# A change to a kernel

A Trainium2 kernel in Tile for eight cores. Each change is traced through the code before it is run; then its result is given, and at the end why.

## The inputs

From the reference program:

~~~python
kernel_name = 'mk_conv_preact_d1_conv_nchw128_fff1d3'
_drawn_inputs = setup_float32
def setup_float32(seed: int = 0):
    np.random.seed(seed)
    _w = jnp.asarray
    def _rec_inputs():
        import jax
        import jax.numpy as jnp
        _gk = jax.random.key(0)
        x = -0.0003972 + 0.9999 * jax.random.normal(jax.random.fold_in(_gk, 1), (64, 128, 64, 25), jnp.float32)
        return x
    x = _rec_inputs()
    def _L0_conv_setup():
        import jax, jax.numpy as jnp
        import numpy as np
        N_HEAD = 8
        key = jax.random.key(0)
        ks = jax.random.split(key, 5)
        N, C, T, V = (64, 128, 64, 25)
        x = jax.random.normal(ks[0], (N, C, T, V), dtype=jnp.float32)
        Wa = jax.random.normal(ks[1], (C, C), dtype=jnp.float32) * (1.0 / np.sqrt(C))
        ba = jax.random.normal(ks[2], (C,), dtype=jnp.float32) * 0.01
        Wp = jax.random.normal(ks[3], (C, C), dtype=jnp.float32) * (1.0 / np.sqrt(C))
        bp = jax.random.normal(ks[4], (C,), dtype=jnp.float32) * 0.01
        temp = jnp.ones((N_HEAD, 1), dtype=jnp.float32)
        denom_bias = jnp.zeros((N_HEAD, 1, 1), dtype=jnp.float32)
        return {'x': x, 'Wa': Wa, 'ba': ba, 'Wp': Wp, 'bp': bp, 'temp': temp, 'denom_bias': denom_bias}
    _L0_conv_all = _L0_conv_setup()
    _L0_conv_in = {k: v for k, v in _L0_conv_all.items() if k in ('Wa', 'ba', 'Wp', 'bp', 'temp', 'denom_bias', )}
    del _L0_conv_all
    return {
        "x": x,
        "L0_conv_Wa": _L0_conv_in["Wa"],
        "L0_conv_ba": _L0_conv_in["ba"],
        "L0_conv_Wp": _L0_conv_in["Wp"],
        "L0_conv_bp": _L0_conv_in["bp"],
        "L0_conv_temp": _L0_conv_in["temp"],
        "L0_conv_denom_bias": _L0_conv_in["denom_bias"],
    }
def setup_float32(seed=0):
    import zlib
    import numpy as np
    out = dict(_drawn_inputs(seed))
    spreads = {'L0_conv_temp': (1.0, 0.6), 'L0_conv_denom_bias': (0.0, 2.0)}
    factors = {'L0_conv_Wa': 25.622, 'L0_conv_ba': 200.0, 'L0_conv_Wp': 25.876, 'L0_conv_bp': 8.0}
    for name, (base, spread) in spreads.items():
        noise = np.random.default_rng([zlib.crc32(name.encode()), seed]).standard_normal(out[name].shape)
        drawn = base * np.exp(spread * noise) if base else spread * noise
        out[name] = jnp.asarray(drawn.astype(out[name].dtype))
    for name, factor in factors.items():
        out[name] = (out[name] * factor).astype(out[name].dtype)
    return out
def setup_inputs():
    return {k: jnp.asarray(v).astype(jnp.bfloat16) for k, v in setup_float32(0).items()}
~~~

## The kernel

This version passes the check below. Parts that the changes do not touch are left out, as marked.

~~~python
import numpy as np
import ml_dtypes
from concourse import mybir, bass
from concourse.libnrt import PhysicalAddress, get_dma_mask_from_physical, logical_to_physical_core_id
BF = mybir.dt.bfloat16
F32 = mybir.dt.float32
F16 = mybir.dt.float16
A = mybir.AluOpType
AF = mybir.ActivationFunctionType
AX = mybir.AxisListType.X
EPS_DEN = 1e-8
NB = 13
T = 1600
HALF = [(0, 6), (6, 13)]
LO = [0, 768]
LEN = [768, 832]
RING = 3
PERIOD = 232.9
CHOICE = dict(
    xn='20111000', sqA='22012110', evA='11010010', sqB='00221101', evB='11001000', cr='01000001', sq1='11010101',
    q='10010011', prA='11011000', prB='00000000', pr0='10101111', qT='00010000', cr2='11101110', yA='00001000',
    fA='01001000', gA='00000000', yB='01010000', fB='11110000', gB='00100100')
FIRST = dict(
    bn0=621.5, bn1=930.9, bn2=-96.4, bn3=337.2, f0=-10.9, f1=686.7, f2=-103.4, f3=550.2, f4=-628.1, xn=-22.6,
    WA=-548.5, wA=-244.0, sqA=73.4, TA=454.9, evA=-419.5, WB=-431.9, wB=-28.4, sqB=62.9, TB=84.0, evB=-41.4,
    triA=-249.9, sumA=-130.7, sumB=-177.5, split=-132.4, turn=220.9, cr=-145.3, carA=-21.5, triB=-196.9,
    carB=168.3, lnA=102.2, invA=327.9, mulA=657.0, lnB=5.4, invB=-563.0, mulB=215.3, lgA=393.8, lgB=-131.8,
    sq1=361.5, max0=-347.6, max1=180.6, max2=399.6, max3=22.3, e=-434.6, q=74.7, C=-55.7, d=173.9, lnd=8.1,
    prA=246.9, prB=102.1, pr0=442.3, q2=890.9, qt=400.3, qT=-182.2, triA2=-107.1, sumA2=88.0, sumB2=313.1,
    split2=-255.0, turn2=-147.0, cr2=-24.8, carA2=-263.4, triB2=-60.5, carB2=125.2, ldA=20.7, selA=334.9,
    rA=-461.2, yA=5.1, oA=-308.7, fA=-676.5, gA=-20.0, ldB=-189.3, selB=459.8, rB=-637.2, yB=192.3, oB=84.5,
    fB=396.3, gB=848.5, X=42.3, wait=344.4, N=-286.4, XA=247.3, XB=115.0)
LAG = 0.2
class Plan:
    def __init__(self, pools):
        self.jobs, self.names, self.pools = [], {}, dict(pools)
    def add(self, name, engine, time, after, run, take=None, give=None, at=0.0, rank=0.0):
        kind, s = name.rsplit(".", 1)
        options = engine if isinstance(engine, dict) else {engine: time}
        engine = list(options)[int(CHOICE.get(kind, "0" * 8)[int(s)])]
        job = dict(name=name, kind=kind, engine=engine, time=options[engine], run=run, take=take, options=options,
                   give=give, at=at, rank=rank, after=[self.names[a] for a in after if a in self.names], users=[])
        for a in job["after"]:
            a["users"].append(job)
        self.jobs.append(job)
        self.names[name] = job
    def order(self):
        tail = {}
        for job in reversed(self.jobs):
            tail[job["name"]] = job["time"] + max([tail[u["name"]] + LAG for u in job["users"]], default=0.0)
        key = lambda job: job["rank"] + FIRST.get(job["kind"], -tail[job["name"]])
        free = dict(self.pools)
        engine_free = {}
        left = list(self.jobs)
        done, now, placed, gives = {}, 0.0, [], []
        while left:
            for t, kind in [g for g in gives if g[0] <= now]:
                free[kind] += 1
            gives = [g for g in gives if g[0] > now]
            moved, next_time = False, float("inf")
            for job in sorted(left, key=key):
                if any(a["name"] not in done for a in job["after"]):
                    continue
                engine = job["engine"]
                ready = max([job["at"], engine_free.get(engine, 0.0)] + [
                    done[a["name"]][0] + (LAG if done[a["name"]][1] != engine else 0.06) for a in job["after"]])
                if ready > now + 1e-9:
                    next_time = min(next_time, ready)
                    continue
                if job["take"] and not free[job["take"]]:
                    continue
                if job["take"]:
                    free[job["take"]] -= 1
                end = now + job["time"]
                engine_free[engine] = end
                done[job["name"]] = (end, engine)
                if job["give"]:
                    gives.append((end + LAG, job["give"]))
                placed.append((now, job, engine))
                left.remove(job)
                moved = True
                break
            if not moved:
                next_time = min([next_time] + [g[0] for g in gives])
                assert next_time < float("inf"), [job["name"] for job in left[:9]]
                now = next_time
        return placed
def input_shard_spec():
    return {"x": (("core_a", "core_b", "hbm"), None, None, None)}
def blk_tokens(b):
    return (1472, 1600) if b == 12 else (128 * b, 128 * b + 128)
def const_bf16():
    i = np.arange(128)
    eye = np.eye(128)
    tri = (i[:, None] <= i[None, :]).astype(np.float32)
    late = (i[:, None] >= 64).astype(np.float32)
    head = (i[:, None] // 16 == np.arange(8)[None, :]).astype(np.float32)
    cols = [eye, tri, tri * late, np.ones((128, 128)), np.ones((128, 128)) * late, head]
    return np.concatenate(cols, axis=1).astype(ml_dtypes.bfloat16)
def const_carry():
    cm = np.zeros((128, T), np.float32)
    t = np.arange(T)
    for k in range(12):
        cm[k] = cm[32 + k] = t >= 128 * (k + 1)
    return cm.astype(ml_dtypes.bfloat16)
def const_select():
    m = np.zeros((NB + 1, 8, NB, 8, 16), np.float32)
    for b in range(NB):
        for h in range(8):
            m[b, h, b, h] = -1.0
            m[NB, h, b, h] = 1.0
    return m.reshape(112, NB * 128).astype(np.float16)
def const_f32():
    i = np.arange(128)
    eye = np.eye(128)
    avg = (i[:, None] // 4 == i[None, :] // 4) * 0.25
    return np.concatenate([eye, avg, np.ones((128, 128))], axis=1).astype(np.float32)
def kernel(tc, ins, outs):
    nc = tc.nc
    ctx = nc.allow_low_precision(reason="bf16 operands of fp32 accumulations")
    with ctx:
        _kernel(tc, nc, ins, outs)
def _kernel(tc, nc, ins, outs):
    V, S, G, PE = nc.vector, nc.scalar, nc.gpsimd, nc.tensor
# ... lines 125 to 130 left out
    with tc.sbuf_pool(name="const", bufs=1) as cp, \
# ... lines 132 to 136 left out
        xs = [cp.tile([128, T], BF, name=f"x{s}") for s in range(8)]
        land = [lp.tile([128, 7, T], BF, name=f"land{k}") for k in range(RING)]
        cb = cp.tile([128, 5 * 128 + 8], BF, name="cb")
        cf = cp.tile([128, 384], F32, name="cf")
        cm = cp.tile([128, T], BF, name="cm")
        sel = cp.tile([112, NB, 128], F16, name="sel")
        wa_n = cp.tile([128, 128], BF, name="wa_n")
        wp_n = cp.tile([128, 128], BF, name="wp_n")
        vec = cp.tile([128, 2], BF, name="vec")
        tmpb = cp.tile([128, 8], BF, name="tmpb")
# ... lines 147 to 159 left out
        eye, tri, tri12, ones, ones64 = (cb[:, 128 * k:128 * k + 128] for k in range(5))
        eyef, avgf, onesf = (cf[:, 128 * k:128 * k + 128] for k in range(3))
        waT = cp.tile([128, 128], BF, name="waT")
        wpT = cp.tile([128, 128], BF, name="wpT")
        tb = cp.tile([128, 8], BF, name="tb")
        bias = cp.tile([128, 2], F32, name="bias")
        t0 = smp.tile([128, 1024], BF, name="T", tag="s")
        PE.transpose(t0[:, 0:128], wa_n[:], eye)
        PE.transpose(t0[:, 128:256], wp_n[:], eye)
        V.tensor_copy(out=waT[:], in_=t0[:, 0:128])
        V.tensor_scalar(out=wpT[:], in0=t0[:, 128:256], scalar1=-1.0, scalar2=None, op0=A.mult)
        V.tensor_tensor(out=tb[:], in0=tmpb[:], in1=cb[:, 640:648], op=A.mult)
        V.tensor_copy(out=bias[:, 1:2], in_=vec[:, 1:2])
        s0 = smp.tile([128, 512], F32, name="sm", tag="s")
        PE.matmul(s0[:, 0:1], lhsT=waT[:], rhs=vec[:, 1:2], start=True, stop=True)
        V.tensor_tensor(out=bias[:, 0:1], in0=vec[:, 0:1], in1=s0[:, 0:1], op=A.subtract)
        crs = [cp.tile([128, 128], BF, name=f"cr{k}") for k in range(4)]
        hls = [cp.tile([128, 44], BF, name=f"hl{k}") for k in range(4)]
        for c in crs + hls:
            V.memset(c[:], 0.0)
        eyeh = cp.tile([128, 128], F16, name="eyeh")
        V.tensor_copy(out=eyeh[:], in_=eye)
        def copy(engine, out, in_):
            if engine == "act":
                S.activation(out=out, in_=in_, func=AF.Identity)
            else:
                V.tensor_copy(out=out, in_=in_)
        epsb = cp.tile([128, 1], F32, name="epsb")
        V.memset(epsb[:], 1e-5)
        tinyb = cp.tile([128, 1], F32, name="tinyb")
        V.memset(tinyb[:], 1e-18)
        mvs = cp.tile([128, 8, 2], F32, name="mvs")
        rs = cp.tile([128, 2, 8], F32, name="rs")
        qs = [cp.tile([128, NB + 1, 8], F32, name=f"q{k}") for k in range(3)]
        for q in qs:
            V.memset(q[:, NB], 0.0)
        SL = [slice(LO[h], LO[h] + LEN[h]) for h in range(2)]
        ENG = dict(dve=V, pool=G, act=S)
        plan = Plan(dict(big=3, s=2))
        def add_stats(s):
            t = {}
            for k in range(4):
                def run(engine, k=k):
                    if k == 0:
                        t["st"] = wp.tile([128, 4, 6], F32, name="st", bufs=3)
                    V.bn_stats(out=t["st"][:, k], in_=xs[s][:, 400 * k:400 * k + 400])
                    if k == 3:
                        V.bn_aggr(out=mvs[:, s], in_=t["st"][:])
                plan.add(f"bn{k}.{s}", "dve", 0.485 + 0.1 * (k == 3), [f"bn{k - 1}.{s}"] if k else [], run,
                         at=1.4 + 0.3 * k if s == 0 else 4.0 + 1.25 * s, rank=PERIOD * s)
        def add_norm(a, z):
            n = z - a
            mean, var = mvs[:, a:z, 0], mvs[:, a:z, 1]
            t = {}
            def f0(engine):
                m2 = t["m2"] = wp.tile([128, 6], F32, name="m2")
                V.tensor_tensor(out=m2[:, 0:n], in0=mean, in1=mean, op=A.mult)
                V.tensor_tensor(out=var, in0=var, in1=m2[:, 0:n], op=A.add)
            def f1(engine):
                p = t["p"] = smp.tile([128, 512], F32, name="avg", tag="s")
                PE.matmul(p[:, 0:2 * n], lhsT=avgf, rhs=mvs[:, a:z].rearrange("p s k -> p (s k)"),
                          start=True, stop=True)
            def f2(engine):
                m2, g = t["m2"], wp.tile([128, 6, 2], F32, name="g")
                t["g"] = g
                V.tensor_copy(out=g[:, 0:n].rearrange("p s k -> p (s k)"), in_=t["p"][:, 0:2 * n])
                V.tensor_tensor(out=m2[:, 0:n], in0=g[:, 0:n, 0], in1=g[:, 0:n, 0], op=A.mult)
                V.tensor_tensor(out=m2[:, 0:n], in0=g[:, 0:n, 1], in1=m2[:, 0:n], op=A.subtract)
            def f3(engine):
                m2 = t["m2"]
                S.activation(out=m2[:, 0:n], in_=m2[:, 0:n], func=AF.Ln, bias=epsb[:])
                S.activation(out=rs[:, 0, a:z], in_=m2[:, 0:n], func=AF.Exp, scale=-0.5)
            def f4(engine):
                m2, g = t["m2"], t["g"]
                V.tensor_tensor(out=m2[:, 0:n], in0=g[:, 0:n, 0], in1=rs[:, 0, a:z], op=A.mult)
                V.tensor_scalar(out=rs[:, 1, a:z], in0=m2[:, 0:n], scalar1=-1.0, scalar2=bias[:, 1:2],
                                op0=A.mult, op1=A.add)
            last = [f"bn3.{s}" for s in range(a, z)]
            r = PERIOD * a
            plan.add(f"f0.{a}", "dve", 0.33, last, f0, rank=r)
            plan.add(f"f1.{a}", "pe", 0.1, [f"f0.{a}"], f1, take="s", rank=r)
            plan.add(f"f2.{a}", "dve", 0.46, [f"f1.{a}"], f2, give="s", rank=r)
            plan.add(f"f3.{a}", "act", 0.43, [f"f2.{a}"], f3, rank=r)
            for s in range(a, z):
                plan.add(f"f4.{s}", "dve", 0.33 if s == a else 0.001, [f"f3.{a}"], f4 if s == a else lambda engine: None,
                         rank=r)
        def add_sample(s):
            t = {}
            r = PERIOD * s
            b_of = [range(*HALF[h]) for h in range(2)]
            def add(name, engine, time, after, run, **kw):
                plan.add(f"{name}.{s}", engine, time, [a if "." in a else f"{a}.{s}" for a in after], run, rank=r, **kw)
            def before(k, *names):
                return [f"{n}.{s - k}" for n in names]
            def pad(p):
                return [p[:, c0:min(c0 + 512, 1024)] for c0 in (0, 512)]
            def xn(engine):
                t["xn"] = wp.tile([128, T], BF, name="xn", bufs=5)
# ... lines 258 to 261 left out
                    ENG[engine].tensor_scalar(out=t["xn"][:], in0=xs[s][:], scalar1=rs[:, 0, s:s + 1],
                                              scalar2=rs[:, 1, s:s + 1], op0=A.mult, op1=A.add)
            add("xn", dict(pool=1.65, dve=0.65, act=1.6), 0, ["f4"] + before(5, "oA", "oB"), xn)
            def wmat(h):
                def run(engine):
                    p = t["w", h] = bigp.tile([128, 1024], F32, name="big")
                    for c0 in range(0, LEN[h], 512):
                        n = min(512, LEN[h] - c0)
                        a = LO[h] + c0
                        PE.matmul(p[:, c0:c0 + n], lhsT=waT[:], rhs=t["xn"][:, a:a + n], start=True, stop=True)
                return run
            def wout(h):
                def run(engine):
                    if "w" not in t:
                        t["w"] = wp.tile([128, T], BF, name="w", bufs=4)
                    S.activation(out=t["w"][:, SL[h]], in_=t["w", h][:, 0:LEN[h]], func=AF.Identity, bias=bias[:, 0:1])
                return run
            def square(h):
                def run(engine):
                    if "sq" not in t:
                        t["sq"] = wp.tile([128, T], BF, name="sq", bufs=3)
                    w = t["w"][:, SL[h]]
                    if engine == "act":
                        S.activation(out=t["sq"][:, SL[h]], in_=w, func=AF.Square)
                    else:
                        ENG[engine].tensor_tensor(out=t["sq"][:, SL[h]], in0=w, in1=w, op=A.mult)
                return run
            def transposes(h):
                def run(engine):
                    tp = t["T", h] = smp.tile([128, 1024], BF, name="T", tag="s")
                    for b in b_of[h]:
                        a, z = blk_tokens(b)
                        c0 = 128 * (b - HALF[h][0])
                        PE.transpose(tp[:, c0:c0 + 128], t["sq"][:, a:z], eye)
                return run
            def evacuate(h):
                def run(engine):
                    if "sqT" not in t:
                        t["sqT"] = wp.tile([128, NB, 128], BF, name="sqT")
                    b0, b1 = HALF[h]
                    src = t["T", h][:, 0:128 * (b1 - b0)].rearrange("p (b c) -> p b c", c=128)
                    copy(engine, t["sqT"][:, b0:b1], src)
                return run
            for h, H in enumerate("AB"):
                add("W" + H, "pe", 0.42, ["xn"], wmat(h), take="big")
                add("w" + H, "act", (0.79, 0.84)[h], ["W" + H] + before(4, "yA", "yB"), wout(h), give="big")
                add("sq" + H, dict(pool=(1.6, 1.72)[h], dve=(0.47, 0.5)[h], act=(0.84, 0.9)[h]), 0, ["w" + H] + before(3, "mulA", "mulB"),
                    square(h))
                add("T" + H, "pe", 0.44, ["sq" + H], transposes(h), take="s")
                add("ev" + H, dict(dve=(0.47, 0.53)[h], act=(0.69, 0.8)[h]), 0, ["T" + H] + before(2, "triA", "sumB", "triB", "sq1"),
                    evacuate(h), give="s")
            def first_half(key):
                def run(engine):
                    p = t[key, 0] = bigp.tile([128, 1024], F32, name="big")
                    for b in b_of[0]:
                        PE.matmul(p[:, 128 * b:128 * b + 128], lhsT=t[key][:, b], rhs=tri, start=b % 4 == 0, stop=False,
                                  skip_group_check=True)
                return run
            def sums(key, h):
                def run(engine):
                    for b in range(6 * h, 6 * h + 6):
                        PE.matmul(t[key, 0][:, 1008 + b:1009 + b], lhsT=t[key][:, b], rhs=ones[:, 0:1], start=False,
                                  stop=False, skip_group_check=True)
                return run
            def split(key, hl):
                def run(engine):
                    sums = t[key, 0][:, 1008:1020]
                    V.tensor_copy(out=hl[:, 0:12], in_=sums)
                    V.tensor_tensor(out=hl[:, 32:44], in0=sums, in1=hl[:, 0:12], op=A.subtract)
                return run
            def turn_sums(key, hl):
                def run(engine):
                    PE.matmul(t[key, 0][0:44, 768:896], lhsT=hl[:], rhs=eye, start=False, stop=False,
                              skip_group_check=True)
                return run
            def copy_sums(key, cr):
                def run(engine):
                    copy(engine, cr[0:44, :], t[key, 0][0:44, 768:896])
                return run
            def second_half(key):
                def run(engine):
                    p = t[key, 1] = bigp.tile([128, 1024], F32, name="big")
                    for b in b_of[1]:
                        c0 = 128 * (b - 6)
                        w = 64 if b == 12 else 128
                        m = tri12[:, 64:128] if b == 12 else tri
                        PE.matmul(p[:, c0:c0 + w], lhsT=t[key][:, b], rhs=m, start=c0 % 512 == 0, stop=False,
                                  skip_group_check=True)
                return run
            def carry(key, cr, h):
                def run(engine):
                    for c0 in range(0, LEN[h], 512):
                        w = min(512, LEN[h] - c0)
                        PE.matmul(t[key, h][:, c0:c0 + w], lhsT=cr[:], rhs=cm[:, LO[h] + c0:LO[h] + c0 + w],
                                  start=False, stop=True, skip_group_check=True)
                return run
            def add_cumsum(key, u, k, inA, inB):
                add("triA" + u, "pe", 0.4, inA, first_half(key), take="big")
                add("sumA" + u, "pe", 0.16, ["triA" + u], sums(key, 0))
                add("sumB" + u, "pe", 0.16, ["sumA" + u] + inB, sums(key, 1))
                add("split" + u, "dve", 0.3, ["sumB" + u] + before(2, "turn" + u), split(key, hls[k]))
                add("turn" + u, "pe", 0.12, ["split" + u], turn_sums(key, hls[k]))
                add("cr" + u, dict(dve=0.2, act=0.17), 0, ["turn" + u] + before(2, "carA" + u, "carB" + u),
                    copy_sums(key, crs[k]))
                add("carA" + u, "pe", 0.4, ["cr" + u], carry(key, crs[k], 0))
                add("triB" + u, "pe", 0.45, inB, second_half(key), take="big")
                add("carB" + u, "pe", 0.43, ["cr" + u, "triB" + u], carry(key, crs[k], 1))
            add_cumsum("sqT", "", 2 * (s % 2), ["evA"], ["evB"])
            def log(h):
                def run(engine):
                    t["l", h] = wp.tile([128, 832], F32, name="l")
                    S.activation(out=t["l", h][:, 0:LEN[h]], in_=t["sqT", h][:, 0:LEN[h]], func=AF.Ln, bias=tinyb[:])
                return run
            def inverse(h):
                def run(engine):
                    if "ratio" not in t:
                        t["ratio"] = wp.tile([128, T], BF, name="ratio")
                    S.activation(out=t["ratio"][:, SL[h]], in_=t["l", h][:, 0:LEN[h]], func=AF.Exp, scale=-1.0)
                return run
            def ratio(h):
                def run(engine):
                    x = t["ratio"][:, SL[h]]
                    V.tensor_scalar(out=x, in0=x, scalar1=1e12, scalar2=None, op0=A.min)
                    V.tensor_tensor(out=x, in0=x, in1=t["sq"][:, SL[h]], op=A.mult)
                return run
            def logits(h):
                def run(engine):
                    if h == 0:
                        t["sm"] = smp.tile([128, 512], F32, name="sm", tag="s")
                    for b in b_of[h]:
                        a, z = blk_tokens(b)
                        PE.matmul(t["sm"][:, 8 * b:8 * b + 8], lhsT=t["ratio"][:, a:z], rhs=tb[:], start=b == 0,
                                  stop=False, skip_group_check=True)
                return run
            for h, H in enumerate("AB"):
                add("ln" + H, "act", 0.84, ["car" + H], log(h), give="big")
                add("inv" + H, "act", 0.79, ["ln" + H] + before(2, "lgA", "lgB"), inverse(h))
                add("mul" + H, "dve", (0.87, 0.92)[h], ["inv" + H], ratio(h))
            add("lgA", "pe", 0.15, ["mulA", "mulB"], logits(0), take="s")
            add("lgB", "pe", 0.18, ["lgA"], logits(1))
            def plus1(engine):
                t["sq1"] = wp.tile([128, NB, 128], BF, name="sq1")
                ENG[engine].tensor_scalar(out=t["sq1"][:].rearrange("p b c -> p (b c)"),
                                          in0=t["sqT"][:].rearrange("p b c -> p (b c)"),
                                          scalar1=1.0, scalar2=1.0, op0=A.mult, op1=A.add)
            add("sq1", dict(dve=0.5, pool=1.7), 0, ["evA", "evB"] + before(2, "prA", "prB"), plus1)
            def max0(engine):
                t["mx"] = wp.tile([128, 8], BF, name="mx")
                V.tensor_reduce(out=t["mx"][:], in_=t["sm"][:, 0:104].rearrange("p (b h) -> p h b", h=8), axis=AX, op=A.max)
            def max1(engine):
                PE.matmul(t["sm"][0:8, 256:384], lhsT=t["mx"][:], rhs=eye, start=False, stop=False,
                          skip_group_check=True)
            def max2(engine):
                m8 = wp.tile([8, 1], F32, name="m8")
                t["dg"] = wp.tile([8, 8], BF, name="dg")
                V.tensor_reduce(out=m8[:], in_=t["sm"][0:8, 256:384], axis=AX, op=A.max)
                V.tensor_scalar(out=t["dg"][:], in0=eye[0:8, 0:8], scalar1=m8[:], scalar2=-1.0, op0=A.mult, op1=A.mult)
            def max3(engine):
                PE.matmul(t["sm"][:, 0:104].rearrange("p (b h) -> p b h", h=8), lhsT=ones[0:8, :],
                          rhs=t["dg"][:].unsqueeze(1).to_broadcast([8, NB, 8]), start=False, stop=True,
                          skip_group_check=True)
            def expo(engine):
                t["e"] = wp.tile([128, NB, 8], BF, name="e", bufs=3)
                S.activation(out=t["e"][:].rearrange("p b h -> p (b h)"), in_=t["sm"][:, 0:104], func=AF.Exp)
            def copy_q(engine):
                copy(engine, qs[s % 3][:, 0:NB].rearrange("p b h -> p (b h)"), t["sm"][:, 0:104])
            def total_e(engine):
                p = t["C"] = smp.tile([128, 512], F32, name="C", tag="s")
# ... lines 430 to 436 left out
            def denominators(engine):
                c = t["C"][:, 0:112].rearrange("p (b h) -> p b h", h=8)
                t["ez"] = wp.tile([128, 8], F32, name="ez")
                t["d"] = wp.tile([128, 14, 8], F32, name="d")
                V.tensor_scalar(out=t["ez"][:], in0=c[:, 13], scalar1=EPS_DEN, scalar2=None, op0=A.mult)
                V.tensor_tensor(out=t["d"][:], in0=c, in1=t["ez"][:].unsqueeze(1).to_broadcast([128, 14, 8]), op=A.add)
            def log_d(engine):
                S.activation(out=t["d"][:], in_=t["d"][:], func=AF.Ln)
            add("max0", "dve", 0.18, ["lgB"], max0)
            add("max1", "pe", 0.12, ["max0"], max1)
            add("max2", "dve", 0.46, ["max1"], max2)
            add("max3", "pe", 0.06, ["max2"], max3)
            add("e", "act", 0.16, ["max3"] + before(3, "prA", "prB"), expo)
            add("q", dict(dve=0.18, act=0.2), 0, ["max3", "e"] + before(3, "qt"), copy_q, give="s")
            add("C", "pe", 0.69, ["e"], total_e, take="s")
            add("d", "dve", 0.39, ["C"], denominators, give="s")
            add("lnd", "act", 0.19, ["d"], log_d)
            def products(h):
                def run(engine):
                    if "pr" not in t:
                        t["pr"] = wp.tile([128, NB, 128], BF, name="pr")
                    b0, b1 = HALF[h]
                    n = 8 * (b1 - b0)
                    e = t["e"][:, b0:b1].rearrange("p b h -> p (b h)").unsqueeze(2).to_broadcast([128, n, 16])
                    ENG[engine].tensor_tensor(out=t["pr"][:, b0:b1].rearrange("p b (h d) -> p (b h) d", d=16),
                                              in0=t["sq1"][:, b0:b1].rearrange("p b (h d) -> p (b h) d", d=16),
                                              in1=e, op=A.mult)
                return run
            def plus_eps(engine):
                first = t["pr"][0:1, 0].rearrange("p (h d) -> p h d", d=16)
                ENG[engine].tensor_tensor(out=first, in0=first,
                                          in1=t["ez"][0:1].unsqueeze(2).to_broadcast([1, 8, 16]), op=A.add)
            add("prA", dict(pool=1.42, dve=0.87), 0, ["e", "sq1"] + before(2, "triA2", "triB2", "sumB2"), products(0))
            add("prB", dict(pool=1.64, dve=1.0), 0, ["prA"], products(1))
            add("pr0", dict(pool=0.35, dve=0.2), 0, ["prA", "d"], plus_eps)
            def exponent(engine):
                t["q2"] = wp.tile([128, NB + 1, 8], F16, name="q2")
                V.scalar_tensor_tensor(out=t["q2"][:], in0=qs[s % 3][:], scalar=-1000.0, in1=t["d"][:], op0=A.max,
                                       op1=A.add)
            def turn_q(engine):
                t["qt"] = smp.tile([128, 512], F32, name="qt", tag="s")
                PE.matmul(t["qt"][0:112, 0:128], lhsT=t["q2"][:].rearrange("p b h -> p (b h)"), rhs=eyeh[:], start=True,
                          stop=True)
            def copy_qT(engine):
                t["qT"] = wp.tile([112, 128], F16, name="qT")
                copy(engine, t["qT"][:], t["qt"][0:112, 0:128])
# ... lines 483 to 486 left out
            def log_den(h):
                def run(engine):
                    p = t["pr", h][:, 0:LEN[h]]
                    S.activation(out=p, in_=p, func=AF.Ln)
                return run
            def select(h):
                def run(engine):
                    for b in b_of[h]:
                        c0 = 128 * (b - HALF[h][0])
                        n = 64 if b == 12 else 128
                        PE.matmul(t["pr", h][:, c0:c0 + n], lhsT=sel[:, b], rhs=t["qT"][:, 128 - n:128], start=False,
                                  stop=True, skip_group_check=True)
                return run
            def weight(h):
                def run(engine):
                    t["r", h] = wp.tile([128, 832], BF, name="r2")
                    S.activation(out=t["r", h][:, 0:LEN[h]], in_=t["pr", h][:, 0:LEN[h]], func=AF.Exp, scale=-1.0)
                return run
            def value(h):
                def run(engine):
                    if "y" not in t:
                        t["y"] = wp.tile([128, T], BF, name="y")
                    ENG[engine].tensor_tensor(out=t["y"][:, SL[h]], in0=t["r", h][:, 0:LEN[h]], in1=t["w"][:, SL[h]], op=A.mult)
                return run
            def project(h):
                def run(engine):
                    o = t["o", h] = bigp.tile([128, 1024], F32, name="big")
                    for c0 in range(0, LEN[h], 512):
                        n = min(512, LEN[h] - c0)
                        a = LO[h] + c0
                        PE.matmul(o[:, c0:c0 + n], lhsT=eye, rhs=t["xn"][:, a:a + n], start=True, stop=False)
                        PE.matmul(o[:, c0:c0 + n], lhsT=wpT[:], rhs=t["y"][:, a:a + n], start=False, stop=True)
                return run
            def final(h):
                def run(engine):
                    if engine == "act":
                        t["o2", h] = wp.tile([128, 832], BF, name="o2")
                        S.activation(out=t["o2", h][:, 0:LEN[h]], in_=t["o", h][:, 0:LEN[h]], func=AF.Relu)
                    else:
                        V.scalar_tensor_tensor(out=xs[s][:, SL[h]], in0=t["o", h][:, 0:LEN[h]], scalar=0.0,
                                               in1=xs[s][:, SL[h]], op0=A.max, op1=A.add)
                return run
            def residual(h):
                def run(engine):
                    if ("o2", h) in t:
                        x = xs[s][:, SL[h]]
                        ENG[engine].tensor_tensor(out=x, in0=t["o2", h][:, 0:LEN[h]], in1=x, op=A.add)
# ... lines 534 to 548 left out
        def send(cc, s, h):
# ... lines 550 to 553 left out
            for arm in tc.SwitchCoreId([mybir.EngineType.Pool, mybir.EngineType.SP], n=128):
# ... lines 555 to 570 left out
                else:
                    if s >= RING and not h:
                        cc.wait_inc(free[s - RING], count(0, rank), acquire_for_writing=[place[:, rank - 1]],
                                    block_collective=True)
                    cc.remote_dma(place[:, rank - 1, cols], xs[s][:, cols], remote_sem=sems[rank - 1],
# ... lines 576 to 588 left out
~~~

## The check

Each version is built for the chip and then run in the instruction-level simulator with its race detector on. The run must end, and the outputs must be finite and agree with the reference within bounds. A version can fail by a data race, a semaphore race, a deadlock, NaN or inf, wrong values, a read of memory that it has not written, or a refusal by the build. The simulator fills memory that was never written with NaN and refuses most reads of bytes that still belong to an earlier tile. Tile gives a tile its slot at its first write; tiles of one tag take their slots in the order in which the code first writes them, while other ready work may be reordered; a deadlock over slots is found when the kernel is built.

## Change 1, to the kernel above

~~~diff
--- before.py
+++ after.py
@@ -15,40 +15,65 @@
 LO = [0, 768]
 LEN = [768, 832]
 RING = 3
-PERIOD = 232.9
 CHOICE = dict(
-    xn='20111000', sqA='22012110', evA='11010010', sqB='00221101', evB='11001000', cr='01000001', sq1='11010101',
-    q='10010011', prA='11011000', prB='00000000', pr0='10101111', qT='00010000', cr2='11101110', yA='00001000',
-    fA='01001000', gA='00000000', yB='01010000', fB='11110000', gB='00100100')
-FIRST = dict(
-    bn0=621.5, bn1=930.9, bn2=-96.4, bn3=337.2, f0=-10.9, f1=686.7, f2=-103.4, f3=550.2, f4=-628.1, xn=-22.6,
-    WA=-548.5, wA=-244.0, sqA=73.4, TA=454.9, evA=-419.5, WB=-431.9, wB=-28.4, sqB=62.9, TB=84.0, evB=-41.4,
-    triA=-249.9, sumA=-130.7, sumB=-177.5, split=-132.4, turn=220.9, cr=-145.3, carA=-21.5, triB=-196.9,
-    carB=168.3, lnA=102.2, invA=327.9, mulA=657.0, lnB=5.4, invB=-563.0, mulB=215.3, lgA=393.8, lgB=-131.8,
-    sq1=361.5, max0=-347.6, max1=180.6, max2=399.6, max3=22.3, e=-434.6, q=74.7, C=-55.7, d=173.9, lnd=8.1,
-    prA=246.9, prB=102.1, pr0=442.3, q2=890.9, qt=400.3, qT=-182.2, triA2=-107.1, sumA2=88.0, sumB2=313.1,
-    split2=-255.0, turn2=-147.0, cr2=-24.8, carA2=-263.4, triB2=-60.5, carB2=125.2, ldA=20.7, selA=334.9,
-    rA=-461.2, yA=5.1, oA=-308.7, fA=-676.5, gA=-20.0, ldB=-189.3, selB=459.8, rB=-637.2, yB=192.3, oB=84.5,
-    fB=396.3, gB=848.5, X=42.3, wait=344.4, N=-286.4, XA=247.3, XB=115.0)
+    xn='20100001', sqA='00112121', evA='11011010', sqB='20101110', evB='11000000', sumA='01110100',
+    sumB='11010011', cr='11100000', q='11100011', s1A='00111111', s1B='11110000', prA='10100000', prB='00110001',
+    pr0='10000000', qT='00010101', sumA2='00000000', sumB2='00000000', cr2='01111101', yA='01001000',
+    fA='00101000', gA='10110001', yB='01100000', fB='00000000', gB='01001010')
+PLACE = dict(
+    bn0=(0, 8, 11, 17, 23, 29, 38, 47), bn1=(1, 9, 14, 31, 44, 53, 62, 69), bn2=(2, 13, 21, 36, 50, 59, 67, 73),
+    bn3=(3, 15, 27, 41, 55, 64, 70, 81), f0={0: 4, 1: 19, 2: 88}, f1={0: 5, 1: 22, 2: 92}, f2={0: 6, 1: 26, 2: 95},
+    f3={0: 7, 1: 30, 2: 99}, f4=(10, 33, 104, 107, 108, 109, 110, 111), xn=(12, 37, 114, 132, 120, 206, 258, 349),
+    WA=(16, 48, 130, 143, 231, 299, 343, 432), WB=(18, 57, 119, 169, 265, 331, 368, 465),
+    wA=(20, 51, 134, 151, 236, 303, 351, 436), wB=(24, 60, 122, 176, 271, 337, 375, 471),
+    sqA=(25, 56, 141, 159, 241, 309, 369, 442), sqB=(28, 65, 131, 188, 278, 344, 381, 477),
+    TB=(32, 72, 136, 204, 283, 350, 406, 488), TA=(34, 66, 150, 164, 248, 322, 384, 455),
+    evB=(35, 76, 144, 213, 286, 354, 413, 492), evA=(39, 78, 154, 172, 266, 341, 394, 463),
+    triB=(40, 79, 156, 228, 293, 361, 428, 499), s1A=(42, 85, 158, 215, 273, 345, 407, 469),
+    sumB=(43, 83, 167, 230, 296, 365, 430, 502), triA=(45, 86, 162, 198, 277, 357, 403, 476),
+    s1B=(46, 80, 148, 218, 289, 360, 418, 498), sumA=(49, 90, 166, 205, 281, 364, 417, 480),
+    turn=(52, 93, 173, 234, 301, 371, 433, 505), cr=(54, 94, 175, 238, 304, 374, 437, 508),
+    carA=(58, 97, 177, 240, 305, 378, 439, 510), carB=(61, 100, 180, 245, 311, 376, 445, 513),
+    lnA=(63, 102, 181, 244, 310, 385, 443, 514), lnB=(68, 117, 184, 250, 318, 380, 451, 519),
+    invA=(71, 113, 189, 254, 324, 399, 466, 524), invB=(74, 127, 194, 260, 326, 389, 459, 528),
+    mulA=(75, 118, 201, 264, 330, 409, 473, 529), mulB=(77, 137, 208, 272, 336, 404, 468, 533),
+    lgA=(82, 142, 214, 279, 342, 414, 478, 536), lgB=(84, 146, 217, 282, 347, 415, 481, 538),
+    max0=(87, 149, 220, 284, 352, 420, 483, 540), max1=(89, 152, 221, 290, 356, 421, 484, 541),
+    max2=(91, 157, 224, 291, 358, 424, 487, 544), max3=(96, 161, 226, 295, 363, 426, 490, 547),
+    e=(98, 165, 229, 297, 366, 429, 493, 550), prA=(101, 171, 233, 308, 370, 438, 496, 552),
+    C=(103, 174, 235, 302, 373, 435, 501, 553), prB=(105, 179, 239, 317, 379, 447, 503, 559),
+    q=(106, 170, 232, 300, 372, 434, 495, 551), d=(112, 178, 243, 306, 377, 440, 507, 557),
+    lnd=(115, 183, 249, 312, 383, 446, 509, 560), pr0=(116, 187, 246, 316, 388, 444, 512, 561),
+    triA2=(121, 193, 259, 321, 396, 454, 521, 562), triB2=(123, 190, 256, 325, 392, 458, 518, 564),
+    q2=(124, 197, 253, 315, 391, 450, 516, 563), sumA2=(125, 199, 261, 327, 400, 461, 525, 565),
+    qt=(126, 202, 255, 319, 395, 452, 520, 566), sumB2=(128, 195, 263, 329, 397, 462, 522, 567),
+    qT=(129, 212, 270, 334, 401, 457, 523, 568), turn2=(133, 203, 267, 333, 405, 467, 526, 569),
+    cr2=(135, 207, 269, 335, 408, 470, 527, 570), carB2=(138, 210, 275, 339, 411, 474, 530, 572),
+    carA2=(139, 209, 274, 338, 410, 472, 531, 571), ldB=(140, 216, 280, 346, 416, 479, 532, 574),
+    ldA=(145, 211, 276, 340, 412, 475, 534, 573), selB=(147, 223, 287, 353, 423, 486, 535, 577),
+    selA=(153, 219, 285, 348, 419, 482, 539, 575), rB=(155, 225, 292, 359, 425, 489, 537, 578),
+    rA=(160, 222, 288, 355, 422, 485, 542, 576), yB=(163, 237, 298, 367, 431, 497, 543, 581),
+    yA=(168, 227, 294, 362, 427, 491, 546, 579), oA=(182, 242, 307, 387, 441, 494, 548, 580),
+    oB=(185, 251, 314, 382, 449, 506, 545, 582), fA=(186, 247, 313, 393, 448, 500, 555, 583),
+    fB=(191, 257, 323, 386, 456, 511, 549, 584), gA=(192, 252, 320, 398, 453, 504, 556, 585),
+    gB=(196, 262, 328, 390, 460, 515, 554, 587), X={0: 200, 1: 268, 2: 332, 3: 402, 4: 464, 5: 517, 6: 558},
+    XA={7: 586}, XB={7: 588})
 LAG = 0.2
 class Plan:
     def __init__(self, pools):
         self.jobs, self.names, self.pools = [], {}, dict(pools)
-    def add(self, name, engine, time, after, run, take=None, give=None, at=0.0, rank=0.0):
+    def add(self, name, engine, time, after, run, take=None, give=None, at=0.0):
         kind, s = name.rsplit(".", 1)
         options = engine if isinstance(engine, dict) else {engine: time}
         engine = list(options)[int(CHOICE.get(kind, "0" * 8)[int(s)])]
-        job = dict(name=name, kind=kind, engine=engine, time=options[engine], run=run, take=take, options=options,
-                   give=give, at=at, rank=rank, after=[self.names[a] for a in after if a in self.names], users=[])
+        job = dict(name=name, kind=kind, engine=engine, time=options[engine], run=run, take=(take or "").split(), options=options,
+                   give=(give or "").split(), at=at, after=[self.names[a] for a in after if a in self.names], users=[])
         for a in job["after"]:
             a["users"].append(job)
         self.jobs.append(job)
         self.names[name] = job
     def order(self):
-        tail = {}
-        for job in reversed(self.jobs):
-            tail[job["name"]] = job["time"] + max([tail[u["name"]] + LAG for u in job["users"]], default=0.0)
-        key = lambda job: job["rank"] + FIRST.get(job["kind"], -tail[job["name"]])
+        key = lambda job: PLACE[job["kind"]][int(job["name"].rsplit(".", 1)[1])]
         free = dict(self.pools)
         engine_free = {}
         left = list(self.jobs)
@@ -67,15 +92,14 @@
                 if ready > now + 1e-9:
                     next_time = min(next_time, ready)
                     continue
-                if job["take"] and not free[job["take"]]:
+                if not all(free[kind] for kind in job["take"]):
                     continue
-                if job["take"]:
-                    free[job["take"]] -= 1
+                for kind in job["take"]:
+                    free[kind] -= 1
                 end = now + job["time"]
                 engine_free[engine] = end
                 done[job["name"]] = (end, engine)
-                if job["give"]:
-                    gives.append((end + LAG, job["give"]))
+                gives += [(end + LAG, kind) for kind in job["give"]]
                 placed.append((now, job, engine))
                 left.remove(job)
                 moved = True
@@ -101,7 +125,7 @@
     cm = np.zeros((128, T), np.float32)
     t = np.arange(T)
     for k in range(12):
-        cm[k] = cm[32 + k] = t >= 128 * (k + 1)
+        cm[k] = t >= 128 * (k + 1)
     return cm.astype(ml_dtypes.bfloat16)
 def const_select():
     m = np.zeros((NB + 1, 8, NB, 8, 16), np.float32)
@@ -174,8 +198,8 @@
         PE.matmul(s0[:, 0:1], lhsT=waT[:], rhs=vec[:, 1:2], start=True, stop=True)
         V.tensor_tensor(out=bias[:, 0:1], in0=vec[:, 0:1], in1=s0[:, 0:1], op=A.subtract)
         crs = [cp.tile([128, 128], BF, name=f"cr{k}") for k in range(4)]
-        hls = [cp.tile([128, 44], BF, name=f"hl{k}") for k in range(4)]
-        for c in crs + hls:
+        tots = [cp.tile([128, 12], BF, name=f"tot{k}") for k in range(4)]
+        for c in crs:
             V.memset(c[:], 0.0)
         eyeh = cp.tile([128, 128], F16, name="eyeh")
         V.tensor_copy(out=eyeh[:], in_=eye)
@@ -195,18 +219,18 @@
             V.memset(q[:, NB], 0.0)
         SL = [slice(LO[h], LO[h] + LEN[h]) for h in range(2)]
         ENG = dict(dve=V, pool=G, act=S)
-        plan = Plan(dict(big=3, s=2))
+        plan = Plan(dict(big=3, s=2, open=1))
         def add_stats(s):
             t = {}
             for k in range(4):
                 def run(engine, k=k):
                     if k == 0:
-                        t["st"] = wp.tile([128, 4, 6], F32, name="st", bufs=3)
+                        t["st"] = wp.tile([128, 4, 6], F32, name="st", bufs=8)
                     V.bn_stats(out=t["st"][:, k], in_=xs[s][:, 400 * k:400 * k + 400])
                     if k == 3:
                         V.bn_aggr(out=mvs[:, s], in_=t["st"][:])
                 plan.add(f"bn{k}.{s}", "dve", 0.485 + 0.1 * (k == 3), [f"bn{k - 1}.{s}"] if k else [], run,
-                         at=1.4 + 0.3 * k if s == 0 else 4.0 + 1.25 * s, rank=PERIOD * s)
+                         at=1.4 + 0.3 * k if s == 0 else 4.0 + 1.25 * s)
         def add_norm(a, z):
             n = z - a
             mean, var = mvs[:, a:z, 0], mvs[:, a:z, 1]
@@ -235,20 +259,17 @@
                 V.tensor_scalar(out=rs[:, 1, a:z], in0=m2[:, 0:n], scalar1=-1.0, scalar2=bias[:, 1:2],
                                 op0=A.mult, op1=A.add)
             last = [f"bn3.{s}" for s in range(a, z)]
-            r = PERIOD * a
-            plan.add(f"f0.{a}", "dve", 0.33, last, f0, rank=r)
-            plan.add(f"f1.{a}", "pe", 0.1, [f"f0.{a}"], f1, take="s", rank=r)
-            plan.add(f"f2.{a}", "dve", 0.46, [f"f1.{a}"], f2, give="s", rank=r)
-            plan.add(f"f3.{a}", "act", 0.43, [f"f2.{a}"], f3, rank=r)
+            plan.add(f"f0.{a}", "dve", 0.33, last, f0)
+            plan.add(f"f1.{a}", "pe", 0.1, [f"f0.{a}"], f1, take="s")
+            plan.add(f"f2.{a}", "dve", 0.46, [f"f1.{a}"], f2, give="s")
+            plan.add(f"f3.{a}", "act", 0.43, [f"f2.{a}"], f3)
             for s in range(a, z):
-                plan.add(f"f4.{s}", "dve", 0.33 if s == a else 0.001, [f"f3.{a}"], f4 if s == a else lambda engine: None,
-                         rank=r)
+                plan.add(f"f4.{s}", "dve", 0.33 if s == a else 0.001, [f"f3.{a}"], f4 if s == a else lambda engine: None)
         def add_sample(s):
             t = {}
-            r = PERIOD * s
             b_of = [range(*HALF[h]) for h in range(2)]
             def add(name, engine, time, after, run, **kw):
-                plan.add(f"{name}.{s}", engine, time, [a if "." in a else f"{a}.{s}" for a in after], run, rank=r, **kw)
+                plan.add(f"{name}.{s}", engine, time, [a if "." in a else f"{a}.{s}" for a in after], run, **kw)
             def before(k, *names):
                 return [f"{n}.{s - k}" for n in names]
             def pad(p):
@@ -297,7 +318,7 @@
             def evacuate(h):
                 def run(engine):
                     if "sqT" not in t:
-                        t["sqT"] = wp.tile([128, NB, 128], BF, name="sqT")
+                        t["sqT"] = wp.tile([128, NB, 128], BF, name="sqT", bufs=3)
                     b0, b1 = HALF[h]
                     src = t["T", h][:, 0:128 * (b1 - b0)].rearrange("p (b c) -> p b c", c=128)
                     copy(engine, t["sqT"][:, b0:b1], src)
@@ -307,8 +328,8 @@
                 add("w" + H, "act", (0.79, 0.84)[h], ["W" + H] + before(4, "yA", "yB"), wout(h), give="big")
                 add("sq" + H, dict(pool=(1.6, 1.72)[h], dve=(0.47, 0.5)[h], act=(0.84, 0.9)[h]), 0, ["w" + H] + before(3, "mulA", "mulB"),
                     square(h))
-                add("T" + H, "pe", 0.44, ["sq" + H], transposes(h), take="s")
-                add("ev" + H, dict(dve=(0.47, 0.53)[h], act=(0.69, 0.8)[h]), 0, ["T" + H] + before(2, "triA", "sumB", "triB", "sq1"),
+                add("T" + H, "pe", 0.44, ["sq" + H] + before(3, "triA", "triB", "prA", "prB"), transposes(h), take="s")
+                add("ev" + H, dict(dve=(0.47, 0.53)[h], act=(0.69, 0.8)[h]), 0, ["T" + H] + before(3, "triA", "triB", "prA", "prB"),
                     evacuate(h), give="s")
             def first_half(key):
                 def run(engine):
@@ -317,26 +338,20 @@
                         PE.matmul(p[:, 128 * b:128 * b + 128], lhsT=t[key][:, b], rhs=tri, start=b % 4 == 0, stop=False,
                                   skip_group_check=True)
                 return run
-            def sums(key, h):
-                def run(engine):
-                    for b in range(6 * h, 6 * h + 6):
-                        PE.matmul(t[key, 0][:, 1008 + b:1009 + b], lhsT=t[key][:, b], rhs=ones[:, 0:1], start=False,
-                                  stop=False, skip_group_check=True)
-                return run
-            def split(key, hl):
-                def run(engine):
-                    sums = t[key, 0][:, 1008:1020]
-                    V.tensor_copy(out=hl[:, 0:12], in_=sums)
-                    V.tensor_tensor(out=hl[:, 32:44], in0=sums, in1=hl[:, 0:12], op=A.subtract)
-                return run
-            def turn_sums(key, hl):
-                def run(engine):
-                    PE.matmul(t[key, 0][0:44, 768:896], lhsT=hl[:], rhs=eye, start=False, stop=False,
+            def sums(key, tot, h):
+                def run(engine):
+                    n = (6, 6)[h]
+                    src = t[key, h][:, 0:128 * n].rearrange("p (b t) -> p b t", t=128)[:, :, 127]
+                    copy(engine, tot[:, 6 * h:6 * h + n], src)
+                return run
+            def turn_sums(key, tot):
+                def run(engine):
+                    PE.matmul(t[key, 0][0:12, 768:896], lhsT=tot[:], rhs=eye, start=False, stop=False,
                               skip_group_check=True)
                 return run
             def copy_sums(key, cr):
                 def run(engine):
-                    copy(engine, cr[0:44, :], t[key, 0][0:44, 768:896])
+                    copy(engine, cr[0:12, :], t[key, 0][0:12, 768:896])
                 return run
             def second_half(key):
                 def run(engine):
@@ -356,16 +371,16 @@
                                   start=False, stop=True, skip_group_check=True)
                 return run
             def add_cumsum(key, u, k, inA, inB):
-                add("triA" + u, "pe", 0.4, inA, first_half(key), take="big")
-                add("sumA" + u, "pe", 0.16, ["triA" + u], sums(key, 0))
-                add("sumB" + u, "pe", 0.16, ["sumA" + u] + inB, sums(key, 1))
-                add("split" + u, "dve", 0.3, ["sumB" + u] + before(2, "turn" + u), split(key, hls[k]))
-                add("turn" + u, "pe", 0.12, ["split" + u], turn_sums(key, hls[k]))
+                small = dict(dve=0.08, act=0.17)
+                add("triA" + u, "pe", 0.4, inA, first_half(key), take="big open")
+                add("sumA" + u, small, 0, ["triA" + u] + before(2, "turn" + u), sums(key, tots[k], 0))
+                add("triB" + u, "pe", 0.45, inB, second_half(key), take="big", give="open")
+                add("sumB" + u, small, 0, ["triB" + u] + before(2, "turn" + u), sums(key, tots[k], 1))
+                add("turn" + u, "pe", 0.12, ["sumA" + u, "sumB" + u], turn_sums(key, tots[k]))
                 add("cr" + u, dict(dve=0.2, act=0.17), 0, ["turn" + u] + before(2, "carA" + u, "carB" + u),
                     copy_sums(key, crs[k]))
                 add("carA" + u, "pe", 0.4, ["cr" + u], carry(key, crs[k], 0))
-                add("triB" + u, "pe", 0.45, inB, second_half(key), take="big")
-                add("carB" + u, "pe", 0.43, ["cr" + u, "triB" + u], carry(key, crs[k], 1))
+                add("carB" + u, "pe", 0.43, ["cr" + u], carry(key, crs[k], 1))
             add_cumsum("sqT", "", 2 * (s % 2), ["evA"], ["evB"])
             def log(h):
                 def run(engine):
@@ -399,12 +414,6 @@
                 add("mul" + H, "dve", (0.87, 0.92)[h], ["inv" + H], ratio(h))
             add("lgA", "pe", 0.15, ["mulA", "mulB"], logits(0), take="s")
             add("lgB", "pe", 0.18, ["lgA"], logits(1))
-            def plus1(engine):
-                t["sq1"] = wp.tile([128, NB, 128], BF, name="sq1")
-                ENG[engine].tensor_scalar(out=t["sq1"][:].rearrange("p b c -> p (b c)"),
-                                          in0=t["sqT"][:].rearrange("p b c -> p (b c)"),
-                                          scalar1=1.0, scalar2=1.0, op0=A.mult, op1=A.add)
-            add("sq1", dict(dve=0.5, pool=1.7), 0, ["evA", "evB"] + before(2, "prA", "prB"), plus1)
             def max0(engine):
                 t["mx"] = wp.tile([128, 8], BF, name="mx")
                 V.tensor_reduce(out=t["mx"][:], in_=t["sm"][:, 0:104].rearrange("p (b h) -> p h b", h=8), axis=AX, op=A.max)
@@ -451,6 +460,16 @@
             add("C", "pe", 0.69, ["e"], total_e, take="s")
             add("d", "dve", 0.39, ["C"], denominators, give="s")
             add("lnd", "act", 0.19, ["d"], log_d)
+            def plus1(h):
+                def run(engine):
+                    if plan.names[f"pr{'AB'[h]}.{s}"]["engine"] == "pool":
+                        if "sq1" not in t:
+                            t["sq1"] = wp.tile([128, NB, 128], BF, name="sq1")
+                        b0, b1 = HALF[h]
+                        ENG[engine].tensor_scalar(out=t["sq1"][:, b0:b1].rearrange("p b c -> p (b c)"),
+                                                  in0=t["sqT"][:, b0:b1].rearrange("p b c -> p (b c)"),
+                                                  scalar1=1.0, scalar2=1.0, op0=A.mult, op1=A.add)
+                return run
             def products(h):
                 def run(engine):
                     if "pr" not in t:
@@ -458,15 +477,24 @@
                     b0, b1 = HALF[h]
                     n = 8 * (b1 - b0)
                     e = t["e"][:, b0:b1].rearrange("p b h -> p (b h)").unsqueeze(2).to_broadcast([128, n, 16])
-                    ENG[engine].tensor_tensor(out=t["pr"][:, b0:b1].rearrange("p b (h d) -> p (b h) d", d=16),
-                                              in0=t["sq1"][:, b0:b1].rearrange("p b (h d) -> p (b h) d", d=16),
-                                              in1=e, op=A.mult)
+                    out = t["pr"][:, b0:b1].rearrange("p b (h d) -> p (b h) d", d=16)
+                    if engine == "pool":
+                        G.tensor_tensor(out=out, in0=t["sq1"][:, b0:b1].rearrange("p b (h d) -> p (b h) d", d=16),
+                                        in1=e, op=A.mult)
+                    else:
+                        V.scalar_tensor_tensor(out=out, in0=t["sqT"][:, b0:b1].rearrange("p b (h d) -> p (b h) d", d=16),
+                                               scalar=1.0, in1=e, op0=A.add, op1=A.mult)
                 return run
             def plus_eps(engine):
                 first = t["pr"][0:1, 0].rearrange("p (h d) -> p h d", d=16)
                 ENG[engine].tensor_tensor(out=first, in0=first,
                                           in1=t["ez"][0:1].unsqueeze(2).to_broadcast([1, 8, 16]), op=A.add)
-            add("prA", dict(pool=1.42, dve=0.87), 0, ["e", "sq1"] + before(2, "triA2", "triB2", "sumB2"), products(0))
+            engine = {H: ("pool", "dve")[int(CHOICE["pr" + H][s])] for H in "AB"}
+            for h, H in enumerate("AB"):
+                on = engine[H] == "pool"
+                add("s1" + H, dict(dve=0.27 * on, pool=(0.72, 0.83)[h] * on), 0, ["ev" + H] + before(2, "prA", "prB"),
+                    plus1(h))
+            add("prA", dict(pool=1.42, dve=0.87), 0, ["e", "s1A", "s1B"] + before(2, "triA2", "triB2"), products(0))
             add("prB", dict(pool=1.64, dve=1.0), 0, ["prA"], products(1))
             add("pr0", dict(pool=0.35, dve=0.2), 0, ["prA", "d"], plus_eps)
             def exponent(engine):
~~~

### Trace

1. The diff, hunk by hunk.
- `PERIOD` and `FIRST` go; `PLACE` gives a number per job kind and sample; `CHOICE` changes.
- `Plan`: `take`/`give` become lists; `rank` goes; the key is a `PLACE` lookup.
- `const_carry`: rows 32..43 of `cm` become zero.
- `hls` [128,44] become `tots` [128,12] bf16, without memset.
- Pool `open=1`; `st` gets 8 bufs; `sqT` gets 3; `T`/`ev` dependencies change.
- Block sums come from column 127 of the triangular products; the `split` job goes; `turn` and `cr` use 12 rows.
- `plus1` is split into `s1A`/`s1B`, made only for Pool products; VectorE products become one `scalar_tensor_tensor`.

2. Does `PLACE` cover every job? The lookup `PLACE[job["kind"]][int(...)]` raises on a missing kind, where `FIRST.get` had a default. `FIRST` also held `wait` and `N`, which `PLACE` lacks. Count: 71 kinds have eight entries (568); `f0`..`f3` have three each (12); `X` has seven; `XA` and `XB` have one each. That makes 589, and the numbers run 0..588. `f0` keys 0, 1, 2 fit norm groups starting at 0, 1 and 2, the last of six samples, which agrees with `m2` of width 6. Lines 534 to 548 are left out, so a `wait` job cannot be excluded by sight. The gap-free numbering is that of a complete job list, and `FIRST` could hold dead keys.

3. Do the new sums give block totals? `first_half` computes `lhsT=t[key][:, b], rhs=tri`, with `tri[i,j]=1` for i <= j. Column 127 sums all 128 tokens. `sums` with h=0 reads columns 127, 255, ..., 767 of `t[key, 0]`, blocks 0..5, into `tot[:, 0:6]`. With h=1 it reads the same columns of `t[key, 1]`, blocks 6..11, into `tot[:, 6:12]`. Block 12 (64 columns at 768) needs no total, since `cm` has only k = 0..11. For `pr`, `plus_eps` must precede `triA2`, whose call is in left-out, untouched lines; `triA2` reads all of `pr` block 0 as before, and its total now comes from that product.

4. Are all twelve columns of `tot` written before `turn` reads `tot[:]`? `turn` depends on `["sumA" + u, "sumB" + u]`, which write 0:6 and 6:12. No memset is needed. Reuse by sample s of the tile of s-2 waits on `before(2, "turn" + u)`, and Tile tracks the access too.

5. PSUM bits for `turn`. `start=b % 4 == 0` fires for b=0 (bank 0) and b=4 (columns 512..1023, bank 1), on all 128 partitions. Block 5 writes 640:768 without start. Columns 768:896 then have clear bits, so `turn_sums` overwrites in `[0:12, 768:896]`. The Trainium skill's PSUM page says that a matmul without first_mm overwrites where the bit is clear. `copy_sums` reads exactly `[0:12, 768:896]`. The removed columns 1008:1020 are read nowhere printed.

6. Does the mid-group read disturb anything? `sumA` reads banks 0 and 1 of the tile on VectorE or ScalarE while the group has `stop=False`. The PSUM page allows a synchronised read of a partial sum. The next writers of that tile are `turn` and `carA`; `turn` depends on `sumA`, `carA` on `cr`. For the second tile, `carB` depends on `cr`, then `turn`, `sumB`, `triB`, so dropping the explicit `"triB" + u` loses no order. Tile adds the semaphores by bank overlap.

7. Carry. `cr[0:12]` holds totals; rows 12..127 keep zeros from `for c in crs: V.memset`. `cm[k] = t >= 128 * (k + 1)` for 12 rows. For t in block 12, all twelve totals are added; block 0 gets none. The lhsT and rhs span 128 partitions, all written.

8. Precision: what did `split` protect? It carried a residual of the bf16 rounding. Now each total is rounded to bf16, at most 2^-8 relative. All terms are non-negative (squares, or e times sq+1), so the sum of rounded totals is off by at most about 0.4 percent. The inverse is stored in bf16 in `ratio`, and r in bf16 `r2`: the same size of rounding. No cancellation of the totals appears. The bounds of the check are not given as numbers, so some risk stays here.

9. Products. `list(options)` for `dict(pool=..., dve=...)` gives pool at digit 0, and `("pool", "dve")[...]` matches. Sample 0: `prA` digit 1 is dve, `prB` digit 0 is pool. `s1A.0` does nothing; `s1B.0` sees pool and creates `sq1`, writing blocks 6..12; `prB.0` reads blocks 6..12. Sample 1: both are pool, both halves written. Sample 2: both are dve, no `sq1` tile. Sample 7: `prA` pool, `prB` dve, only blocks 0..5 written and read. The dve form computes (sqT + 1.0) * e, equal to the old value with one rounding fewer. Operands are SBUF bf16 with a broadcast in1, as the earlier VectorE product had; an immediate scalar appears also in `exponent`. All start at partition 0.

10. Slots of `sqT` with 3 bufs. Its readers are `triA`, `triB`, `s1A`, `s1B` and VectorE products. `ev` of s waits on `triA`, `triB`, `prA`, `prB` of s-3, and `prA` waits on both `s1` jobs. `T` has the same wait, so it does not hold an `s` slot behind them. `sq1`: `s1` waits for `prA`, `prB` of s-2; skipped samples only reduce use. `pr`: the removed `sumB2` no longer reads it; `triA2`, `triB2` are still waited for.

11. Slots not guarded by names, now that order changes. Tag `l`: `lnA.5`=385, `lnB.5`=380, `invB.5`=389, `invA.5`=399, all before `lnA.6`=443. Sample 1: 102, 117 against `invA.1`=113, with sample 0 done at 74. `r2`: `rB.6`=537, `rA.6`=542, `yB.6`=543, `yA.6`=546, after `yB.5`=497. `d`: `d.2`=243 after `q2.1`=197. `qT.2`=270 after `selB.1`=223. Each fits two slots if the emission follows these numbers.

12. PSUM pools. `triA` takes `big open`; `triB` gives `open` back. Only one cumsum can hold a first tile without its second. Likely the other two of three `big` slots belong to W, o or closed cumsums and drain without another `big`. The planner counts before emission, so each first write follows in code the last reader of the slot it takes. `order` asserts if it sticks; the full trip cannot be run on paper, but `PLACE` reads as a recorded order.

13. Space: `sqT` grows by 3328 bytes, `st` by 480; `tots` is smaller. The visible large tiles come to roughly 195000 bytes at two default bufs, against about 212992 usable, so no close sum is needed. PSUM shapes are unchanged.

14. Sends: `X` order is ascending in `PLACE` (200, 268, ..., 558, 586, 588). `send` is partly left out and unchanged; no new wait enters it.

15. No fault is established. The riskiest new access is the strided read of column 127 by `sumA`/`sumB` inside open groups, closed by `["sumA" + u, "sumB" + u]` ahead of `turn`. Residual risks are the coarser carry and a planner dead end. The forecast is a pass.

Verdict before the run: it passes the check (chance of passing: 86 in 100).

### Result

The version passed the check.

## Why change 1 passed

A near version deadlocked:

~~~text
concourse.bass_interp.DeadlockException: Deadlock detected!
Tile st_279 (needed by I-280, InstBNStats from kernel.py::229) is waiting for a slot of tag 'st' (without tag= or offset=, a tile's tag is its name) of pool 'work' (bufs=3); all of that tag's slots are held by st_227, st_240, st_252.
If the tiles on a line above must be live at the same time, raise bufs= for their tag or give some of them another tag.
Core 0, ins I-290, InstBNStats from kernel.py::229 deadlocked waiting for instruction I-280, InstBNStats from kernel.py::229 to start in instruction I-290
[cut]
~~~

From that version to this one:

~~~diff
--- before.py
+++ after.py
@@ -226,5 +226,5 @@
                 def run(engine, k=k):
                     if k == 0:
-                        t["st"] = wp.tile([128, 4, 6], F32, name="st", bufs=3)
+                        t["st"] = wp.tile([128, 4, 6], F32, name="st", bufs=8)
                     V.bn_stats(out=t["st"][:, k], in_=xs[s][:, 400 * k:400 * k + 400])
                     if k == 3:
~~~

The tag `st` is where this version could most easily have broken. Each sample's `bn0` makes one `st` tile, and it stays live until `bn_aggr` in `bn3`.

In `PLACE`, `bn0` is (0, 8, 11, 17, 23, 29, 38, 47) and `bn3` is (3, 15, 27, 41, 55, 64, 70, 81). At 38, `bn0.6` opens a tile while samples 3, 4 and 5 are still open, since their `bn3` comes at 41, 55 and 64. In that order four tiles are live at once.

With `bufs=3`, the near version reports `st_279` waiting for a slot while `st_227`, `st_240` and `st_252` hold all three. These are likely samples 6, 3, 4 and 5. The `bn` calls that would free a slot come later in that order; the next one is `bn3.3` at 41. The message shows a later `bn` call held behind the one that waits: `I-290` waits for `I-280` to start, both InstBNStats.

`bufs=8` gives each of the eight samples its own tile, so no `st` slot is reused. The rule is the message's own: tiles live together need that many slots.

In the earlier kernel, which passed, three slots were enough under the `FIRST` keys with `PERIOD`. A key only ranks the jobs that are ready, so it does not fix the order alone. By those keys `bn1.s`, at 930.9 + 232.9s, comes before `bn0` of s+2, at 1087.3 + 232.9s, and the low-keyed `bn2` and `bn3` follow it, so the keys point to about two open tiles.

On a chip. No chip run of this version is shown, and a pass in the simulator leaves that open.

The trace in hindsight. The forecast was right, but its reasons miss the nearest failure. Steps 1 and 13 record that `st` gets 8 bufs and 480 more bytes. Step 11 applies the deciding test, slot lifetimes under `PLACE`, to `l`, `r2`, `d` and `qT`, never to `st`.

Step 12 claims too much for `open`. `triB` does not depend on `triA`, and `PLACE` puts `triB.0` at 40 before `triA.0` at 45, so `triB` can hold a `big` slot without its first tile and give `open` back before it is taken. The count then reaches 2 and no longer ensures that only one cumsum holds a first tile without its second. 

Steps 11 and 13 rest on a default of two bufs whose pool lines are left out. Step 2 leaves open a `wait` job in left-out lines. Step 12 guesses that `PLACE` is a recorded order. The pass shows that no key was missing, that the planner did not stick and that the slots and the space were enough; it does not show what the default is or how `PLACE` was made. It also settles step 8's doubt about the rounded totals against the check's bounds.

To carry over. When a change rewrites the emission order, count for every rotating tag how many tiles lie between first write and last read in the new order, small statistics tiles included, and compare that count with `bufs`.
